# A change to a kernel

A Trainium2 kernel in raw Bass. Each change is traced through the code before it is run; then its result is given, and at the end why.

## The inputs

From the reference program:

~~~python
kernel_name = 'mk_xattn_seq_d2_seqx_r4_7d4b79'
~~~

The reference program's inputs, by name, type and shape:

~~~text
x: float32 [8, 256, 256]
ctx_1024: float32 [8, 256, 256]
mask_BxS_bf1: bool [8, 256]
L0_xattn_Wv: float32 [256, 256]
L0_xattn_bv: float32 [256]
L0_xattn_Wk: float32 [256, 256]
L0_xattn_bk: float32 [256]
L0_xattn_Wq: float32 [256, 256]
L0_xattn_bq: float32 [256]
L0_xattn_Wo: float32 [256, 256]
L0_xattn_bo: float32 [256]
L0_xattn_gamma: float32 [256]
L0_xattn_beta: float32 [256]
L1_xattn_sa_wq: float32 [256, 256]
L1_xattn_sa_wk: float32 [256, 256]
L1_xattn_sa_wv: float32 [256, 256]
L1_xattn_sa_wo: float32 [256, 256]
L1_xattn_ca_wq: float32 [256, 256]
L1_xattn_ca_wk: float32 [256, 256]
L1_xattn_ca_wv: float32 [256, 256]
L1_xattn_ca_wo: float32 [256, 256]
L1_xattn_w1: float32 [256, 1024]
L1_xattn_b1: float32 [1024]
L1_xattn_w2: float32 [1024, 256]
L1_xattn_b2: float32 [256]
L1_xattn_g1: float32 [256]
L1_xattn_be1: float32 [256]
L1_xattn_g2: float32 [256]
L1_xattn_be2: float32 [256]
L1_xattn_g3: float32 [256]
L1_xattn_be3: float32 [256]
~~~

## The kernel

This version passes the check below. Parts that the changes do not touch are left out, as marked.

~~~python
from contextlib import ExitStack
import numpy as np
# ... lines 3 to 8 stand in the diff
ALU = mybir.AluOpType
AX_X = mybir.AxisListType.X
P = 128
B, S, D = 8, 256, 256
H = 16
DH = D // H
FF = 4 * D
T = S // P
KT = D // P
SCALE = float(DH) ** -0.5
# ... lines 19 to 22 left out
NPART = 3
QUADS = H // 4
CLIP_LO, CLIP_HI = float(np.exp(np.float32(-50.0))), float(np.exp(np.float32(50.0)))
def over_batch(engine, step, loop_from=2):
    for b in range(loop_from):
        step(b, b % 2, b == 0, False)
    with engine.Fori(0, (B - 4) // 2) as pair:
        for j in range(2):
            step(pair * 2 + (loop_from + j), (loop_from + j) % 2, False, False)
    for b in range(loop_from + B - 4, B):
        step(b, b % 2, False, b == B - 1)
def after(engine, sem, value):
    if not isinstance(value, int) or value > 0:
        engine.wait_ge(sem, value)
def reached(engine, seen, sem, value):
    if not isinstance(value, int) or value > 0:
        engine.wait_ge(sem, value)
        engine.sem_inc(seen, 1)
class Chain:
    def __init__(self, engine, sem):
        self.engine, self.sem = engine, sem
    def start(self, done):
        self.done = done
    def link(self, ins):
        self.done = self.done + 1
        ins.then_inc(self.sem, 1)
        self.engine.wait_ge(self.sem, self.done)
class Attention:
    def __init__(self, prev, name, q_src, kv_src, out, w, l0=False, masked=False, eps=1e-5):
# ... lines 52 to 55 left out
        self.own_kv = kv_src is None
# ... lines 57 to 60 left out
        self.units = H // self.heads
        self.norm_steps = 4 if masked else 2
        self.ahead = 2 if l0 else 1
        if prev is None:
            self.g0 = self.front0 = self.scores0 = self.norm0 = self.c0 = self.clip0 = 0
        else:
            prev.next = self
            self.g0 = prev.g(B)
            self.front0, self.scores0 = prev.front(B), prev.scores(B)
            self.norm0, self.c0, self.clip0 = prev.norm(B), prev.c(B), prev.clip(B)
    def all_loaded(self, engine):
        engine.wait_ge(self.loaded, 16 * len(self.loads))
    def g(self, b):
        return b + self.g0
    def front(self, b):
        return b * len(self.jobs) + self.front0
    def at(self, b, job):
        return self.front(b) + self.jobs.index(job) + 1
    def scores(self, b):
        return b * self.units + self.scores0
# ... lines 81 to 86 left out
def attention(nc, m, phases, first_needed, now, ffn):
    L0, self_attn, cross1 = phases
# ... lines 89 to 91 left out
    with ExitStack() as ctx:
        def sem(n):
            return ctx.enter_context(nc.semaphore(n))
        x_in, c_in, r_in = sem("x_in"), sem("c_in"), sem("r_in")
        first_in, now_in = sem("first_in"), sem("now_in")
# ... lines 97 to 99 left out
        ident_filled, ident_ready = sem("ident_filled"), sem("ident_ready")
# ... lines 101 to 103 left out
        scores_full, exp_done, clip_done = sem("scores_full"), sem("exp_done"), sem("clip_done")
        max_full, max_done, max_parts = sem("max_full"), sem("max_done"), sem("max_parts")
        maxT_full, maxT_out, max_packed = sem("maxT_full"), sem("maxT_out"), sem("max_packed")
        acc_full, acc_out = sem("acc_full"), sem("acc_out")
        part_h, part_r, part_m, part_l = sem("part_h"), sem("part_r"), sem("part_m"), sem("part_l")
        q_packed, k_packed = sem("q_packed"), sem("k_packed")
        norm_done, resid_ready = sem("norm_done"), sem("resid_ready")
        y_done, var_done, rstd_done = sem("y_done"), sem("var_done"), sem("rstd_done")
        xn_done, xo_done, x_stored = sem("xn_done"), sem("xo_done"), sem("x_stored")
        dve_norm, dve_max, dve_tail, pool_tail = (sem("dve_norm"), sem("dve_max"), sem("dve_tail"),
                                                  sem("pool_tail"))
        stats_seen, load_seen = sem("stats_seen"), sem("load_seen")
        ffn.semaphores(sem)
# ... lines 117 to 134 left out
        def _(sp):
            def load_inputs(ph, b):
                if ph.prev:
                    after(sp, x_stored, ph.prev.g(b) * 16 + 16)
                    sp.sem_inc(load_seen, 1)
                sp.dma_start(m.xin[:], tok(ph.q_src, b)).then_inc(x_in, 16)
                if not ph.own_kv:
                    sp.dma_start(m.cin[:], tok(ph.kv_src, b)).then_inc(c_in, 16)
            def pack(ph, b, packed, parts, groups, first_part, packed_sem):
                for part, made in enumerate((part_h, part_m, part_l)):
                    reached(sp, load_seen, made, ph.g(b) * 2 + first_part)
                    for g in range(len(groups)):
                        if groups[g] == part:
                            sp.dma_start(packed[g * DH:(g + 1) * DH],
                                         parts[:, part]).then_inc(packed_sem, 16)
            def pack_q_k(ph, b, par):
                pack(ph, b, m.qp[par], m.qs, Q_PARTS, 1, q_packed)
                pack(ph, b, m.kp[par], m.ks, K_PARTS, 2, k_packed)
            def load_residual(ph, b):
                reached(sp, load_seen, y_done, ph.g(b))
                sp.dma_start(m.rin[:], tok(ph.q_src, b)).then_inc(r_in, 16)
            def store_x(ph, b):
                reached(sp, load_seen, xo_done, ph.g(b) + 1)
                sp.dma_start(tok(ph.out, b), m.xo[:]).then_inc(x_stored, 16)
            load_inputs(L0, 0)
            for tile, dram in first_needed:
                sp.dma_start(tile, dram).then_inc(first_in, 16)
            for tile, dram in now:
                sp.dma_start(tile, dram).then_inc(now_in, 16)
            sp.dma_start(*m.mask_load).then_inc(mask_in, 16)
            reached(sp, load_seen, front_full, L0.at(0, "c"))
            load_inputs(L0, 1)
            pack_q_k(L0, 0, 0)
            reached(sp, load_seen, front_full, L0.at(1, "c"))
            load_inputs(L0, 2)
            pack_q_k(L0, 1, 1)
            def load_weights(group):
                for tile, dram in group.loads:
                    sp.dma_start(tile, dram).then_inc(group.loaded, 16)
            def step_l0(ph, b, par, first, last):
                front = front_target(ph, b, last)
                if front:
                    reached(sp, load_seen, front_full, front[0].at(front[1], front[0].last_T))
                if last:
                    load_inputs(ph.next, 1)
                elif isinstance(b, int) and b == B - 3:
# ... lines 181 to 183 left out
                for at, group in ((0, self_attn), (B - 3, cross1), (B - 2, ffn)):
                    if isinstance(b, int) and b == at:
                        load_weights(group)
                if not last:
                    reached(sp, load_seen, maxT_out, b + 2)
                    pack_max(b + 1, 1 - par)
                if front:
                    if not last:
                        reached(sp, load_seen, scores_full, ph.scores(b) + ph.units)
                    pack_q_k(*front, target_parity(ph, par, last))
                load_residual(ph, b)
                if not first:
                    store_x(ph, b - 1)
            def pack_max(b, par):
                sp.dma_start(m.qp[par][MAX_ROW:MAX_ROW + NPART], m.maxT[:]).then_inc(max_packed, 16)
            def step_l1(ph, b, par, first, last):
                front = front_target(ph, b, last)
                if isinstance(b, int) and b < 2:
                    if b or not ph.prev.l0:
                        store_x(ph.prev, B - 2 + b)
                else:
                    store_x(ph, b - 2)
                if front:
                    reached(sp, load_seen, scores_full, ph.scores(b))
                    reached(sp, load_seen, front_full, front[0].at(front[1], front[0].last_T))
                    if last:
                        load_inputs(ph.next, 1)
                    elif isinstance(b, int) and b == B - 2:
                        if ph.next:
                            load_inputs(ph.next, 0)
# ... lines 214 to 219 stand in the diff
            load_weights(L0)
            for ph in phases:
# ... lines 222 to 228 stand in the diff
        @block.tensor
        def _(pe):
            def mm(out, lhsT, rhs, k=0, n=1):
                return nc.tensor.matmul(out, lhsT, rhs, start=(k == 0), stop=(k == n - 1))
            def front_bank(ph, b, job):
                after(pe, front_free, ph.at(b, job) - 1)
            def transposes(ph, b, job):
                src = m.xin if job == "x" else m.cin
                front_bank(ph, b, job)
                pe.wait_ge(*((x_in, ph.g(b) * 16 + 16) if job == "x" else (c_in, ph.c(b) * 16 + 16)))
                for t in range(T):
                    for k in range(KT):
                        last = nc.tensor.transpose(m.ps_front[:, k * S + t * P:k * S + (t + 1) * P],
                                                   src[:, t, k * P:(k + 1) * P], m.ident_f[:])
                last.then_inc(front_full, 1)
# ... lines 244 to 247 left out
            def project_qk(ph, b, job):
                front_bank(ph, b, job)
                srcT = m.xT if job == "q" or ph.own_kv else m.cT
                for mt in range(KT):
                    for k in range(KT):
                        last = mm(m.ps_front[:, mt * S:(mt + 1) * S],
                                  ph.w[job][:, k, mt * P:(mt + 1) * P], srcT[:, k, :], k, KT)
                last.then_inc(front_full, 1)
            def project_v(ph, b):
                front_bank(ph, b, "v")
                srcT = m.xT if ph.own_kv else m.cT
                for t in range(T):
                    for k in range(KT):
                        last = mm(m.ps_front[:, t * D:(t + 1) * D], srcT[:, k, t * P:(t + 1) * P],
                                  ph.w["v"][:, k, :], k, KT)
                last.then_inc(front_full, 1)
            def scores(ph, b, par, u):
                if u == 0:
                    pe.wait_ge(q_packed, ph.g(b) * PACK + PACK)
                    pe.wait_ge(k_packed, ph.g(b) * PACK + PACK)
                    if ph.l0:
                        pe.wait_ge(max_packed, b * 16 + 16)
                whole = isinstance(b, int) and b == 0 and u < 2
                after(pe, exp_done, ph.scores(b) + (0 if whole else u - 1))
                rows = ROWS + NPART if ph.l0 else ROWS
                for i in range(ph.heads):
                    h = u * ph.heads + i
                    bank = (u % 2) * ph.heads + i
                    for kt in range(T):
                        last = mm(m.ps_scores[:, bank, kt * S:(kt + 1) * S],
                                  m.kp[par][0:rows, h, kt * P:(kt + 1) * P], m.qp[par][0:rows, h, :])
                last.then_inc(scores_full, 1)
            def max_scores(b, par, u):
                if u == 0:
                    pe.wait_ge(q_packed, b * PACK + PACK)
                    pe.wait_ge(k_packed, b * PACK + PACK)
                    after(pe, maxT_out, b)
                after(pe, max_done, b * NM + u - 1)
                t, h0 = u // (H // 2), 2 * (u % (H // 2))
                for i in range(2):
                    last = mm(m.ps_scores[:, 2 + u % 2, i * S:(i + 1) * S],
                              m.qp[par][0:ROWS, h0 + i, t * P:(t + 1) * P], m.kp[par][0:ROWS, h0 + i, :])
# ... lines 290 to 297 left out
            def attend(ph, b, par, quad):
                if ph.l0:
                    pe.wait_ge(exp_done, ph.scores(b) + 4 * (quad + 1))
                else:
                    pe.wait_ge(clip_done, ph.clip(b) + 2 * (quad + 1))
                if quad == 0:
                    pe.wait_ge(front_free, ph.at(b, "v"))
# ... lines 305 to 312 left out
            def context_rows(ph, b, half):
                tail_bank(ph, b, half)
                pe.wait_ge(acc_out, ph.g(b) * QUADS + 2 * half + 2)
                for t in range(T):
                    for q2 in range(2):
                        at = (t * 2 + q2) * P
# ... lines 319 to 352 left out
            def step_l0(ph, b, par, first, last):
# ... lines 354 to 412 left out
                if first:
                    ph.all_loaded(pe)
            def step_l1(ph, b, par, first, last):
                front, old = front_target(ph, b, last), tail_target(ph, b, first)
                if last and ph.next:
                    ph.next.all_loaded(pe)
                scores(ph, b, par, 0)
# ... lines 420 to 422 left out
                scores(ph, b, par, 1)
                if front and not front[0].own_kv:
                    transposes(*front, "c")
                attend(*old, 1 - par, QUADS - 1)
                if front:
                    project_qk(*front, "q")
                scores(ph, b, par, 2)
# ... lines 430 to 434 left out
                scores(ph, b, par, 3)
                scores(ph, b, par, 4)
                if front:
                    project_v(*front)
                attend(ph, b, par, 1)
                scores(ph, b, par, 5)
                project_out(*old)
                scores(ph, b, par, 6)
                attend(ph, b, par, 2)
# ... lines 444 to 462 stand in the diff
                act.wait_ge(front_full, ph.at(b, job))
                dst = m.xT if job == "x" else m.cT
                nc.scalar.copy(dst[:].rearrange("p k n -> p (k n)"), m.ps_front[:]).then_inc(front_free, 1)
            def high_part(ph, b, job):
                parts, packed = (m.qs, q_packed) if job == "q" else (m.ks, k_packed)
                act.wait_ge(front_full, ph.at(b, job))
                after(act, packed, ph.g(b) * PACK)
                if ph.l0:
                    for mt in range(KT):
                        last = nc.scalar.activation(parts[:, 0, mt, :], m.ps_front[:, mt * S:(mt + 1) * S],
                                                    ACT.Identity, bias=ph.w["b" + job][:, mt:mt + 1])
                else:
                    last = nc.scalar.copy(parts[:, 0].rearrange("p m n -> p (m n)"), m.ps_front[:])
                last.then_inc(part_h, 1)
            def evac_v(ph, b, par):
                act.wait_ge(front_full, ph.at(b, "v"))
                nc.scalar.copy(m.vaug[par][:, :, :, 0:DH],
                               m.ps_front[:].rearrange("p (t h d) -> p t h d", t=T, h=H)).then_inc(front_free, 1)
            def exp(ph, b, u):
                act.wait_ge(scores_full, ph.scores(b) + u + 1)
                quad, at = u * ph.heads // 4, u * ph.heads % 4
                after(act, acc_full, ph.g(b) * QUADS + quad - 1)
                bank = (u % 2) * ph.heads
                out = m.probs[quad % 2][:, at:at + ph.heads].rearrange("p h t n -> p h (t n)")
                nc.scalar.activation(out, m.ps_scores[:, bank:bank + ph.heads, :], ACT.Exp,
                                     scale=SCALE).then_inc(exp_done, 1)
            def evac_acc(ph, b, quad):
                act.wait_ge(acc_full, ph.g(b) * QUADS + quad + 1)
                after(act, tail_full, ph.g(b) * NTAIL - NTAIL + 1 + quad // 2)
                nc.scalar.copy(m.acc[:, quad, :], m.ps_acc[:, quad % 2, 0:S]).then_inc(acc_out, 1)
            def evac_ctxT(ph, b):
                act.wait_ge(tail_full, ph.g(b) * NTAIL + 3)
                nc.scalar.copy(m.ctxT[:].rearrange("p k n -> p (k n)"), m.ps_tail[:]).then_inc(tail_free, 1)
            def evac_maxT(b):
                act.wait_ge(maxT_full, b + 1)
                after(act, max_packed, b * 16)
                nc.scalar.copy(m.maxT[:], m.ps_scores[:, 2, 0:P].bitcast(BF16)[0:NPART * H, :]
# ... lines 500 to 513 left out
            def step_l0(ph, b, par, first, last):
                front, old = front_target(ph, b, last), tail_target(ph, b, first)
                if old:
                    evac_acc(*old, QUADS - 1)
# ... lines 518 to 584 left out
        def _(dve):
# ... lines 586 to 588 left out
            def lower_parts(ph, b, job):
                parts, packed, i = (m.qs, q_packed, 0) if job == "q" else (m.ks, k_packed, 1)
# ... lines 591 to 604 left out
                dve.sem_inc(front_free, 1)
                nc.vector.tensor_copy(parts[:, 1], m.rest[i][:]).then_inc(part_m, 1)
                if not ph.l0:
                    dve.wait_ge(part_m, ph.g(b) * 2 + i + 1)
                    nc.vector.tensor_tensor(parts[:, 2], m.rest[i][:], parts[:, 1],
                                            ALU.subtract).then_inc(part_l, 1)
            def evac_v(ph, b, par):
                dve.wait_ge(front_full, ph.at(b, "v"))
                nc.vector.tensor_tensor(
                    m.vaug[par][:, :, :, 0:DH], m.ps_front[:].rearrange("p (t h d) -> p t h d", t=T, h=H),
                    ph.w["bv"][:].rearrange("p t (h d) -> p t h d", h=H), ALU.add).then_inc(front_free, 1)
# ... lines 616 to 623 left out
            def split_max(b):
# ... lines 625 to 627 left out
                hp, mp, lp = (m.mparts[:, :, c, :] for c in range(NPART))
# ... lines 629 to 631 left out
                nc.vector.tensor_tensor(lp, m.rrest[:], mp, ALU.subtract).then_inc(max_parts, 1)
            def clip(ph, b, u):
                dve.wait_ge(exp_done, ph.scores(b) + u + 1)
                quad, at = u // 2, 2 * (u % 2)
                p = m.probs[quad % 2][:, at:at + 2].rearrange("p h t n -> p (h t n)")
                nc.vector.tensor_scalar(p, p, CLIP_LO, CLIP_HI, ALU.max, ALU.min).then_inc(clip_done, 1)
            def normalise(ph, b, half):
                norm.start(ph.norm(b) + half * ph.norm_steps)
                dve.wait_ge(tail_full, ph.g(b) * NTAIL + half + 1)
# ... lines 641 to 659 left out
                nc.vector.tensor_tensor(
                    out, rowsT[:, :, :, 0:DH],
                    rden[:].rearrange("p t (h o) -> p t h o", o=1).to_broadcast((P, T, H // 2, DH)),
                    ALU.mult).then_inc(norm_done, 1)
                dve.wait_ge(norm_done, ph.g(b) * 2 + half + 1)
                dve.sem_inc(tail_free, 1)
            def add_and_stats(ph, b):
                tail.start(ph.g(b) * 2)
                dve.wait_ge(tail_full, ph.g(b) * NTAIL + 4)
                if ph.l0:
                    dve.wait_ge(resid_ready, b + 1)
# ... lines 671 to 673 left out
                nc.vector.tensor_tensor(m.y[:].rearrange("p t d -> p (t d)"), m.ps_tail[:],
                                        m.rin[:].rearrange("p t d -> p (t d)"), ALU.add).then_inc(y_done, 1)
                dve.wait_ge(y_done, ph.g(b) + 1)
                dve.sem_inc(tail_free, 1)
                nc.vector.bn_stats(m.stats[:, 0, :], m.y[:, 0, :])
                tail.link(nc.vector.bn_stats(m.stats[:, 1, :], m.y[:, 1, :]))
                dve.sem_inc(stats_seen, 1)
                nc.vector.bn_aggr(m.mv[:, 0, :], m.stats[:, 0, :])
                tail.link(nc.vector.bn_aggr(m.mv[:, 1, :], m.stats[:, 1, :]))
                dve.sem_inc(var_done, 1)
            def scale_rows(ph, b):
                dve.wait_ge(rstd_done, ph.g(b) + 1)
                after(dve, xo_done, ph.g(b))
                for t in range(T):
                    last = nc.vector.tensor_scalar(m.xn[:, t, :], m.y[:, t, :], m.mv[:, t, 0:1],
                                                   m.rstd[:, t:t + 1], ALU.subtract, ALU.mult)
                last.then_inc(xn_done, 1)
# ... lines 691 to 712 left out
            def step_l0(ph, b, par, first, last):
                front, old = front_target(ph, b, last), tail_target(ph, b, first)
# ... lines 715 to 731 left out
                if old:
                    add_and_stats(*old)
                    scale_rows(*old)
            def step_l1(ph, b, par, first, last):
                front, old = front_target(ph, b, last), tail_target(ph, b, first)
# ... lines 737 to 742 left out
                clip(ph, b, 2)
                if front:
                    lower_parts(*front, "k")
                clip(ph, b, 3)
                clip(ph, b, 4)
                clip(ph, b, 5)
                add_and_stats(*old)
                clip(ph, b, 6)
                scale_rows(*old)
                clip(ph, b, 7)
# ... lines 753 to 761 stand in the diff
            tail = Chain(pool, pool_tail)
            def low_part(ph, b, job):
                parts, i = (m.qs, 0) if job == "q" else (m.ks, 1)
                pool.wait_ge(part_m, ph.g(b) * 2 + i + 1)
                nc.gpsimd.tensor_tensor(parts[:, 2], m.rest[i][:], parts[:, 1], ALU.subtract).then_inc(part_l, 1)
            def rstd(ph, b):
                tail.start(ph.g(b) * 2)
                pool.wait_ge(var_done, ph.g(b) + 1)
                tail.link(nc.gpsimd.tensor_tensor(m.vare[:], m.mv[:, :, 1], m.eps[ph.eps][:, 0:T], ALU.add))
                nc.gpsimd.tensor_tensor(m.rstd[:], m.vare[:], m.neg_half[:, 0:T], ALU.pow).then_inc(rstd_done, 1)
            def affine(ph, b):
                tail.start(ph.g(b) * 2 + 1)
                pool.wait_ge(xn_done, ph.g(b) + 1)
                tail.link(nc.gpsimd.tensor_tensor(m.xg[:], m.xn[:], ph.w["gamma"][:], ALU.mult))
                after(pool, x_stored, ph.g(b) * 16)
                nc.gpsimd.tensor_tensor(m.xo[:], m.xg[:], ph.w["beta"][:], ALU.add).then_inc(xo_done, 1)
            def residual(ph, b):
                pool.wait_ge(r_in, ph.g(b) * 16 + 16)
                nc.gpsimd.tensor_tensor(m.rin[:], m.rin[:], ph.w["bo"][:], ALU.add).then_inc(resid_ready, 1)
# ... lines 781 to 788 left out
            for par in range(2):
                last = nc.gpsimd.memset(m.kp[par][MAX_ROW:MAX_ROW + NPART], 1.0)
# ... lines 791 to 793 left out
            for b in range(2):
                low_part(L0, b, "q")
                low_part(L0, b, "k")
            def step(ph, b, par, first, last):
                front, old = front_target(ph, b, last), tail_target(ph, b, first)
                if front and front[0].l0:
                    low_part(*front, "q")
                    low_part(*front, "k")
                if old:
                    rstd(*old)
# ... lines 804 to 813 stand in the diff
            ffn.norm(pool)
class Ffn:
    PAIR = 2
# ... lines 817 to 822 stand in the diff
    def all_loaded(self, engine):
# ... lines 824 to 834 stand in the diff
        self.var_done = sem("ffn_var_done")
        self.vare_done = sem("ffn_vare_done")
        self.rstd_done = sem("ffn_rstd_done")
        self.xn_done = sem("ffn_xn_done")
        self.xg_done = sem("ffn_xg_done")
        self.xo_done = sem("ffn_xo_done")
        self.stored = sem("ffn_stored")
    def steps(self, engine, step):
        step(0, True, False)
        with engine.Fori(1, self.NSTEP - 1) as i:
            step(i, False, False)
# ... lines 846 to 852 stand in the diff
        def store(i):
# ... lines 854 to 872 stand in the diff
                for k in range(KT):
                    last = nc.tensor.transpose(m.ps_scores[:, a, k * S + t * P:k * S + (t + 1) * P],
                                               m.f_x[:, a * T + t, k * P:(k + 1) * P], m.ident_f[:])
            last.then_inc(self.xT_full, 1)
# ... lines 877 to 920 stand in the diff
            if not first:
                for f in range(self.FT):
                    self.gelu(act, i, f, False)
# ... lines 924 to 952 stand in the diff
        for a in range(self.PAIR):
            r = nc.gpsimd.tensor_tensor(m.f_r[:, a * T:(a + 1) * T], m.f_x[:, a * T:(a + 1) * T],
                                        self.w["b2"][:], ALU.add)
        r.then_inc(self.resid_ready, 1)
# ... lines 957 to 978 stand in the diff
class Memory:
    pass
def build(nc, a, out):
    with ExitStack() as ctx:
        def sb(name, shape, dt=F32):
            return ctx.enter_context(nc.sbuf_tensor(name, shape, dt))
        def pair(name, shape, dt):
            return [sb(f"{name}{i}", shape, dt) for i in range(2)]
        m = Memory()
        m.ident_f, m.ident_b = sb("ident_f", [P, P]), sb("ident_b", [P, P], BF16)
        m.mask_u8, m.maskf = sb("mask_u8", [P, B, T], U8), sb("maskf", [P, B, T])
        m.neg_half = sb("neg_half", [P, 2 * T])
        m.eps = {1e-6: sb("eps_l0", [P, 2 * T]), 1e-5: sb("eps_l1", [P, 2 * T])}
        m.xin, m.cin, m.rin = sb("xin", [P, T, D]), sb("cin", [P, T, D]), sb("rin", [P, T, D])
# ... lines 993 to 999 stand in the diff
        m.rmax, m.rrest = sb("rmax", [P, T, H]), sb("rmax_rest", [P, T, H])
        m.mparts, m.maxT = sb("max_parts", [P, T, P // H, H], BF16), sb("maxT", [NPART * H, S], BF16)
        m.den, m.den2, m.rden, m.rden2 = (sb(n, [P, T, H // 2]) for n in ("den", "den2", "rden", "rden2"))
        m.ctx, m.ctxT = sb("ctx", [P, T, D]), sb("ctxT", [P, KT, S])
# ... lines 1004 to 1014 stand in the diff
        m.ps_tail = ctx.enter_context(nc.psum_tensor("ps_tail", [P, 512], F32))
        x1 = nc.dram_tensor("x_after_l0", (B, S, D), F32, kind="Internal").ap()
        x2 = nc.dram_tensor("x_after_self", (B, S, D), F32, kind="Internal").ap()
        x3 = nc.dram_tensor("x_after_cross", (B, S, D), F32, kind="Internal").ap()
        def mat(name, dram):
            n = dram.shape[1]
            t = sb(name, [P, dram.shape[0] // P, n])
            return t, (t[:], dram.rearrange("(k p) n -> p k n", p=P))
        def cols(name, vec):
            t = sb(name, [P, vec.shape[0] // P])
            return t, (t[:], vec.rearrange("(m p) -> p m", p=P))
        def row(name, vec):
            t = sb(name, [P, T, D])
            src = vec.rearrange("(o t d) -> o t d", o=1, t=1).to_broadcast((P, T, D))
            return t, (t[:], src)
        def weights(prefix, names, kind_cols=(), kind_rows=()):
            w, loads = {}, []
            for key, name in names:
                w[key], load = mat(f"{prefix}_{key}", a[name])
                loads.append(load)
            for key, name in kind_cols:
                w[key], load = cols(f"{prefix}_{key}", a[name])
                loads.append(load)
            for key, name in kind_rows:
                w[key], load = row(f"{prefix}_{key}", a[name])
                loads.append(load)
            return w, loads
        w0, l0q = weights("l0", [("q", "L0_xattn_Wq")], [("bq", "L0_xattn_bq")])
        w0k, l0 = weights("l0", [("k", "L0_xattn_Wk"), ("v", "L0_xattn_Wv")], [("bk", "L0_xattn_bk")],
                          [("bv", "L0_xattn_bv")])
        w0o, l0o = weights("l0", [("o", "L0_xattn_Wo")], (),
                           [("bo", "L0_xattn_bo"), ("gamma", "L0_xattn_gamma"), ("beta", "L0_xattn_beta")])
        w0.update(w0k)
        w0.update(w0o)
        ws, ls = weights("sa", [(k, f"L1_xattn_sa_w{k}") for k in "qkvo"], (),
# ... lines 1050 to 1057 stand in the diff
        cross0 = Attention(None, "l0", a["x"], ctx_in, x1, w0, l0=True, eps=1e-6)
        self_attn = Attention(cross0, "sa", x1, None, x2, ws, masked=True)
        cross1 = Attention(self_attn, "ca", x2, ctx_in, x3, wc)
        ffn = Ffn(nc, m, x3, out, wf)
        for group, loads in ((cross0, l0o), (self_attn, ls), (cross1, lc), (ffn, lf)):
            group.loads = loads
        attention(nc, m, [cross0, self_attn, cross1], l0q, l0, ffn)
_INS = ["x", "ctx_1024", "mask_BxS_bf1",
        "L0_xattn_Wv", "L0_xattn_bv", "L0_xattn_Wk", "L0_xattn_bk", "L0_xattn_Wq", "L0_xattn_bq",
        "L0_xattn_Wo", "L0_xattn_bo", "L0_xattn_gamma", "L0_xattn_beta",
        "L1_xattn_sa_wq", "L1_xattn_sa_wk", "L1_xattn_sa_wv", "L1_xattn_sa_wo",
        "L1_xattn_ca_wq", "L1_xattn_ca_wk", "L1_xattn_ca_wv", "L1_xattn_ca_wo",
        "L1_xattn_w1", "L1_xattn_b1", "L1_xattn_w2", "L1_xattn_b2",
# ... lines 1071 to 1073 left out
def kernel(**inputs):
# ... lines 1075 to 1080 left out
    for name in _INS:
        v = inputs[name]
        if name in _BY_HEAD_PAIR:
            lead = v.shape[:-1]
            v = _np.moveaxis(_np.reshape(v, lead + (H // 2, 2, DH)), -3, -1).reshape(lead + (D,))
# ... lines 1086 to 1090 left out
    out = nc.dram_tensor("out_0", (B, S, D), F32, kind="ExternalOutput").ap()
# ... lines 1092 to 1094 left out
~~~

## The check

Each version is built for the chip and then run in the instruction-level simulator with its race detector on. The run must end, and the outputs must be finite and agree with the reference within bounds. A version can fail by a data race, a semaphore race, a deadlock, NaN or inf, wrong values, a read of memory that it has not written, or a refusal by the build. The simulator fills memory that was never written with NaN and refuses most reads of bytes that still belong to an earlier tile. The race detector takes semaphore waits and drains, with what follows from them, as order. Queue order serves between TensorE's matmuls and transposes, except in the row-tile case below; on another engine it does not order a compute instruction's write after an earlier compute instruction's read, whatever the distance. It also counts as data races, when nothing orders them, two engines on one PSUM bank and 32-partition quadrant, reads included; two matmuls from different row tiles of one tiling mode into one bank and quadrant; and two Pool instructions in which different Q7 cores both read or both write the same 16 partitions, the cores being counted from each operand's start partition. A wait on an engine's compute instruction covers its earlier compute instructions. Most reads of SBUF or PSUM bytes last written under another tensor's name are refused, padding included.

## Change 1, to the kernel above

~~~diff
--- before.py
+++ after.py
@@ -3,6 +3,7 @@
 import concourse.bass as bass
 from concourse import mybir
 F32 = mybir.dt.float32
+F32R = mybir.dt.float32r
 BF16 = mybir.dt.bfloat16
 U8 = mybir.dt.uint8
 ACT = mybir.ActivationFunctionType
@@ -214,6 +215,8 @@
                     else:
                         load_inputs(ph, b + 2)
                     pack_q_k(*front, target_parity(ph, par, last))
+                if ph is cross1 and isinstance(b, int) and b == B - 2:
+                    ffn.load(sp, load_seen, 0, x_stored, 2 * B)
                 load_residual(ph, b)
             reached(sp, load_seen, maxT_out, 1)
             pack_max(0, 0)
@@ -222,7 +225,6 @@
                 over_batch(sp, lambda *at: (step_l0 if ph.l0 else step_l1)(ph, *at),
                            loop_from=1 if ph.l0 else 2)
             store_x(ph, B - 2)
-            ffn.load(sp, load_seen, 0, x_stored, 2 * B)
             store_x(ph, B - 1)
             ffn.load_and_store(sp, load_seen, x_stored, 2 * B)
             reached(sp, load_seen, x_stored, 16 * 3 * B)
@@ -444,19 +446,24 @@
                 scores(ph, b, par, 7)
             for ph in phases:
                 over_batch(pe, lambda *at: (step_l0 if ph.l0 else step_l1)(ph, *at))
-            ffn.transposes(pe, 0, exp_done, ph.scores(B))
-            ffn.all_loaded(pe)
+            pe.wait_ge(exp_done, ph.scores(B))
+            ffn.transposes(pe, 0)
+            ffn.weights_split(pe)
             context_rows(ph, B - 1, 0)
             attend(ph, B - 1, (B - 1) % 2, QUADS - 1)
             ffn.up(pe, 0, 0, True)
             context_rows(ph, B - 1, 1)
             ffn.up(pe, 0, 1, True)
             context_back(ph, B - 1)
+            pe.wait_ge(acc_out, ph.g(B) * QUADS)
+            ffn.down(pe, 0, 0, True)
             ffn.up(pe, 0, 2, True)
             project_out(ph, B - 1)
+            ffn.down(pe, 0, 1, True)
             for f in range(3, ffn.FT):
                 ffn.up(pe, 0, f, True)
-            ffn.products(pe, acc_out, ph.g(B) * QUADS)
+                ffn.down(pe, 0, f - 1, True)
+            ffn.products(pe)
         @block.scalar
         def _(act):
             def evac_T(ph, b, job):
@@ -753,9 +760,15 @@
             for ph in phases:
                 over_batch(dve, lambda *at: (step_l0 if ph.l0 else step_l1)(ph, *at))
             normalise(ph, B - 1, 0)
+            ffn.low_x(dve, 0)
             normalise(ph, B - 1, 1)
+            ffn.split_h(dve, 0, 0, True)
+            ffn.split_h(dve, 0, 1, True)
             add_and_stats(ph, B - 1)
+            ffn.split_h(dve, 0, 2, True)
             scale_rows(ph, B - 1)
+            for f in range(3, ffn.FT):
+                ffn.split_h(dve, 0, f, True)
             ffn.rows(dve, stats_seen)
         @block.gpsimd
         def _(pool):
@@ -804,10 +817,13 @@
                     affine(*old)
                 if ph.l0:
                     residual(ph, b)
+                for c, at in enumerate((0, 1, B - 2, B - 1)):
+                    if ph is self_attn and isinstance(b, int) and b == at:
+                        ffn.split_weights(pool, c)
             for ph in phases:
                 ph.all_loaded(pool)
                 over_batch(pool, lambda *at: step(ph, *at))
-            ffn.all_loaded(pool)
+            ffn.weights_split(pool)
             ffn.residual(pool, 0)
             rstd(ph, B - 1)
             affine(ph, B - 1)
@@ -817,6 +833,7 @@
     NT = PAIR * T
     FT = FF // P
     NSTEP = B // PAIR
+    PASSES = ((0, 0), (0, 1), (1, 0))
     def __init__(self, nc, m, x_src, out, w):
         self.nc, self.m, self.x_src, self.out, self.w = nc, m, x_src, out, w
         self.name, self.loads, self.loaded = "ffn", [], None
@@ -824,11 +841,13 @@
         engine.wait_ge(self.loaded, 16 * len(self.loads))
     def semaphores(self, sem):
         self.x_in = sem("ffn_x_in")
+        self.w_high, self.w_low = sem("ffn_w_high"), sem("ffn_w_low")
         self.xT_full = sem("ffn_xT_full")
-        self.xT_out = sem("ffn_xT_out")
+        self.x_high, self.x_low = sem("ffn_x_high"), sem("ffn_x_low")
         self.up_full = sem("ffn_up_full")
         self.gelu_done = sem("ffn_gelu_done")
-        self.down_full = sem("ffn_down_full")
+        self.h_high, self.h_low = sem("ffn_h_high"), sem("ffn_h_low")
+        self.down_done = sem("ffn_down_done")
         self.y_done = sem("ffn_y_done")
         self.resid_ready = sem("ffn_resid_ready")
         self.stats_done = sem("ffn_stats_done")
@@ -846,7 +865,20 @@
         step(self.NSTEP - 1, False, True)
     def tok(self, dram, i):
         return dram[bass.ds(i * self.PAIR, self.PAIR)].rearrange("a (t p) d -> p (a t) d", p=P)
+    def split_weights(self, pool, c):
+        nc, m = self.nc, self.m
+        raw = m.f_staged[c][:].rearrange("p a n -> p (a n)")
+        high, low = ((w[:, part, c % 2].rearrange("p a n -> p (a n)") if c >= 2 else w[:, part, c % 2])
+                     for w, part in ((m.f_w[c // 2], 0), (m.f_w[c // 2], 1)))
+        self.all_loaded(pool)
+        nc.gpsimd.tensor_copy(high, raw).then_inc(self.w_high, 1)
+        pool.wait_ge(self.w_high, c + 1)
+        nc.gpsimd.tensor_tensor(low, raw, high.bitcast(F32), ALU.subtract).then_inc(self.w_low, 1)
+    def weights_split(self, engine):
+        engine.wait_ge(self.w_low, 4)
     def load(self, sp, seen, i, x_stored, before):
+        if isinstance(i, int) and i == 0:
+            reached(sp, seen, self.w_low, 4)
         reached(sp, seen, x_stored, (before + i * self.PAIR + self.PAIR) * 16)
         sp.dma_start(self.m.f_x[:], self.tok(self.x_src, i)).then_inc(self.x_in, 16)
     def load_and_store(self, sp, seen, x_stored, before):
@@ -854,19 +886,17 @@
             reached(sp, seen, self.xo_done, i + 1)
             sp.dma_start(self.tok(self.out, i), self.m.f_xo[:]).then_inc(self.stored, 16)
         def step(i, first, last):
+            if not first:
+                store(i - 1)
             if not last:
                 reached(sp, seen, self.xT_full, i * self.PAIR + self.PAIR)
                 reached(sp, seen, self.resid_ready, i + 1)
                 self.load(sp, seen, i + 1, x_stored, before)
-            if not first:
-                store(i - 1)
         self.steps(sp, step)
         store(self.NSTEP - 1)
         reached(sp, seen, self.stored, 16 * self.NSTEP)
-    def transposes(self, pe, i, exp_done=None, all_exps=None):
+    def transposes(self, pe, i):
         nc, m = self.nc, self.m
-        if exp_done is not None:
-            pe.wait_ge(exp_done, all_exps)
         pe.wait_ge(self.x_in, i * 16 + 16)
         for a in range(self.PAIR):
             for t in range(T):
@@ -877,44 +907,52 @@
     def up(self, pe, i, f, first):
         m = self.m
         if f == 0:
-            pe.wait_ge(self.xT_out, i * self.PAIR + self.PAIR)
+            pe.wait_ge(self.x_low, i * self.PAIR + self.PAIR)
         if not (first and f < 2):
             pe.wait_ge(self.gelu_done, i * self.FT + f - 1)
-        for k in range(KT):
-            mm = self.nc.tensor.matmul(m.ps_scores[:, 2 + f % 2, :], self.w["w1"][:, k, f * P:(f + 1) * P],
-                                       m.f_xT[:, k, :], start=(k == 0), stop=(k == KT - 1))
+        products = [(k, wp, xp) for k in range(KT) for wp, xp in self.PASSES]
+        for n, (k, wp, xp) in enumerate(products):
+            mm = self.nc.tensor.matmul(m.ps_scores[:, 2 + f % 2, :], m.f_w1[:, wp, k, f * P:(f + 1) * P],
+                                       m.f_xT[:, xp, k, :], start=(n == 0), stop=(n == len(products) - 1))
         mm.then_inc(self.up_full, 1)
-    def products(self, pe, acc_out, all_out):
-        nc, m, w = self.nc, self.m, self.w
-        pe.wait_ge(acc_out, all_out)
+    def down(self, pe, i, f, first):
+        m = self.m
+        pe.wait_ge(self.h_low, i * self.FT + f + 1)
+        if f == 0 and not first:
+            pe.wait_ge(self.y_done, i * self.PAIR)
+        for t in range(self.NT):
+            for n, (hp, wp) in enumerate(self.PASSES):
+                mm = self.nc.tensor.matmul(m.ps_acc[:, t // T, (t % T) * D:(t % T + 1) * D],
+                                           m.f_h[:, hp, f % 2, t * P:(t + 1) * P], m.f_w2[:, wp, f // 4, f % 4, :],
+                                           start=(f == 0 and n == 0), stop=(f == self.FT - 1 and n == 2))
+        mm.then_inc(self.down_done, 1)
+    def products(self, pe):
         def step(i, first, last):
-            if not first:
-                for f in range(self.FT):
-                    self.up(pe, i, f, False)
-            if not last:
-                self.transposes(pe, i + 1)
-            for t in range(self.NT):
-                if not (first and t < 2):
-                    pe.wait_ge(self.y_done, i * self.NT + t - 1)
-                for f in range(self.FT):
-                    if t == 0:
-                        pe.wait_ge(self.gelu_done, i * self.FT + f + 1)
-                    mm = nc.tensor.matmul(m.ps_acc[:, t % 2, 0:D], m.f_h[:, f, t * P:(t + 1) * P],
-                                          w["w2"][:, f, :], start=(f == 0), stop=(f == self.FT - 1))
-                mm.then_inc(self.down_full, 1)
+            for f in range(1 if not first else self.FT, self.FT):
+                if f == 1:
+                    self.up(pe, i, 0, False)
+                if f == self.FT - 1 and not last:
+                    self.transposes(pe, i + 1)
+                self.up(pe, i, f, False)
+                self.down(pe, i, f - 1, False)
+            if first:
+                self.transposes(pe, 1)
+            self.down(pe, i, self.FT - 1, first)
         self.steps(pe, step)
     def evac_x(self, act, i):
         nc, m = self.nc, self.m
         for a in range(self.PAIR):
             act.wait_ge(self.xT_full, i * self.PAIR + a + 1)
-            nc.scalar.copy(m.f_xT[:, :, a * S:(a + 1) * S],
-                           m.ps_scores[:, a, :].rearrange("p (k n) -> p k n", k=KT)).then_inc(self.xT_out, 1)
+            if a == 0 and not (isinstance(i, int) and i == 0):
+                act.wait_ge(self.up_full, i * self.FT)
+            nc.scalar.copy(m.f_xT[:, 0, :, a * S:(a + 1) * S],
+                           m.ps_scores[:, a, :].rearrange("p (k n) -> p k n", k=KT)).then_inc(self.x_high, 1)
     def gelu(self, act, i, f, first):
         m = self.m
         act.wait_ge(self.up_full, i * self.FT + f + 1)
-        if not first:
-            act.wait_ge(self.down_full, i * self.NT)
-        self.nc.scalar.activation(m.f_h[:, f, :], m.ps_scores[:, 2 + f % 2, :], ACT.Gelu,
+        if not (first and f < 2):
+            act.wait_ge(self.h_low, i * self.FT + f - 1)
+        self.nc.scalar.activation(m.f_g[:, f % 2, :], m.ps_scores[:, 2 + f % 2, :], ACT.Gelu,
                                   bias=self.w["b1"][:, f:f + 1]).then_inc(self.gelu_done, 1)
     def gelus(self, act):
         def step(i, first, last):
@@ -924,29 +962,64 @@
             if not last:
                 self.evac_x(act, i + 1)
         self.steps(act, step)
+    def low_x(self, dve, i):
+        nc, m = self.nc, self.m
+        for a in range(self.PAIR):
+            dve.wait_ge(self.x_high, i * self.PAIR + a + 1)
+            at = slice(a * S, (a + 1) * S)
+            nc.vector.tensor_tensor(m.f_xT[:, 1, :, at], m.ps_scores[:, a, :].rearrange("p (k n) -> p k n", k=KT),
+                                    m.f_xT[:, 0, :, at].bitcast(F32), ALU.subtract).then_inc(self.x_low, 1)
+    def split_h(self, dve, i, f, first):
+        nc, m = self.nc, self.m
+        dve.wait_ge(self.gelu_done, i * self.FT + f + 1)
+        if not (first and f < 2):
+            dve.wait_ge(self.down_done, i * self.FT + f - 1)
+        high, low = m.f_h[:, 0, f % 2, :], m.f_h[:, 1, f % 2, :]
+        nc.vector.tensor_copy(high, m.f_g[:, f % 2, :]).then_inc(self.h_high, 1)
+        dve.wait_ge(self.h_high, i * self.FT + f + 1)
+        nc.vector.tensor_tensor(low, m.f_g[:, f % 2, :], high.bitcast(F32), ALU.subtract).then_inc(self.h_low, 1)
+    def add_residual(self, dve, i, first):
+        nc, m = self.nc, self.m
+        dve.wait_ge(self.down_done, i * self.FT + self.FT)
+        dve.wait_ge(self.resid_ready, i + 1)
+        if not first:
+            dve.wait_ge(self.xo_done, i)
+        for a in range(self.PAIR):
+            nc.vector.tensor_tensor(m.f_y[:, a * T:(a + 1) * T].rearrange("p t d -> p (t d)"), m.ps_acc[:, a, :],
+                                    m.f_r[:, a * T:(a + 1) * T].rearrange("p t d -> p (t d)"),
+                                    ALU.add).then_inc(self.y_done, 1)
+    def stats(self, dve, seen, i):
+        nc, m = self.nc, self.m
+        dve.wait_ge(self.y_done, i * self.PAIR + self.PAIR)
+        for t in range(self.NT):
+            last = nc.vector.bn_stats(m.f_stats[:, t, :], m.f_y[:, t, :])
+        last.then_inc(self.stats_done, 1)
+        dve.wait_ge(self.stats_done, i + 1)
+        dve.sem_inc(seen, 1)
+        for t in range(self.NT):
+            last = nc.vector.bn_aggr(m.f_mv[:, t, :], m.f_stats[:, t, :])
+        last.then_inc(self.var_done, 1)
+    def scale_rows(self, dve, i):
+        nc, m = self.nc, self.m
+        dve.wait_ge(self.rstd_done, i + 1)
+        for t in range(self.NT):
+            xn = nc.vector.tensor_scalar(m.f_y[:, t, :], m.f_y[:, t, :], m.f_mv[:, t, 0:1],
+                                         m.f_rstd[:, t:t + 1], ALU.subtract, ALU.mult)
+        xn.then_inc(self.xn_done, 1)
     def rows(self, dve, seen):
-        nc, m = self.nc, self.m
         def step(i, first, last):
-            dve.wait_ge(self.resid_ready, i + 1)
-            if not first:
-                dve.wait_ge(self.xn_done, i)
-            for t in range(self.NT):
-                dve.wait_ge(self.down_full, i * self.NT + t + 1)
-                nc.vector.tensor_tensor(m.f_y[:, t, :], m.ps_acc[:, t % 2, 0:D], m.f_r[:, t, :],
-                                        ALU.add).then_inc(self.y_done, 1)
-                dve.wait_ge(self.y_done, i * self.NT + t + 1)
-                nc.vector.bn_stats(m.f_stats[:, t, :], m.f_y[:, t, :]).then_inc(self.stats_done, 1)
-                dve.wait_ge(self.stats_done, i * self.NT + t + 1)
-                dve.sem_inc(seen, 1)
-                nc.vector.bn_aggr(m.f_mv[:, t, :], m.f_stats[:, t, :]).then_inc(self.var_done, 1)
-            dve.wait_ge(self.rstd_done, i + 1)
-            if not first:
-                dve.wait_ge(self.xg_done, i)
-            for t in range(self.NT):
-                xn = nc.vector.tensor_scalar(m.f_xn[:, t, :], m.f_y[:, t, :], m.f_mv[:, t, 0:1],
-                                             m.f_rstd[:, t:t + 1], ALU.subtract, ALU.mult)
-            xn.then_inc(self.xn_done, 1)
+            for f in range(self.FT) if not first else ():
+                self.split_h(dve, i, f, False)
+                if f == 0:
+                    self.stats(dve, seen, i - 1)
+                if f == 3:
+                    self.scale_rows(dve, i - 1)
+            if not last:
+                self.low_x(dve, i + 1)
+            self.add_residual(dve, i, first)
         self.steps(dve, step)
+        self.stats(dve, seen, self.NSTEP - 1)
+        self.scale_rows(dve, self.NSTEP - 1)
     def residual(self, pool, i):
         nc, m = self.nc, self.m
         pool.wait_ge(self.x_in, i * 16 + 16)
@@ -957,22 +1030,23 @@
     def norm(self, pool):
         nc, m, w = self.nc, self.m, self.w
         def step(i, first, last):
-            pool.wait_ge(self.var_done, i * self.NT + self.NT)
+            if not last:
+                pool.wait_ge(self.y_done, i * self.PAIR + self.PAIR)
+                self.residual(pool, i + 1)
+            pool.wait_ge(self.var_done, i + 1)
             nc.gpsimd.tensor_tensor(m.f_vare[:], m.f_mv[:, :, 1], m.eps[1e-5][:], ALU.add).then_inc(self.vare_done, 1)
             pool.wait_ge(self.vare_done, i + 1)
             nc.gpsimd.tensor_tensor(m.f_rstd[:], m.f_vare[:], m.neg_half[:], ALU.pow).then_inc(self.rstd_done, 1)
-            if not last:
-                self.residual(pool, i + 1)
             pool.wait_ge(self.xn_done, i + 1)
             for a in range(self.PAIR):
-                g = nc.gpsimd.tensor_tensor(m.f_xg[:, a * T:(a + 1) * T], m.f_xn[:, a * T:(a + 1) * T],
-                                            w["gamma"][:], ALU.mult)
+                y = m.f_y[:, a * T:(a + 1) * T]
+                g = nc.gpsimd.tensor_tensor(y, y, w["gamma"][:], ALU.mult)
             g.then_inc(self.xg_done, 1)
             pool.wait_ge(self.xg_done, i + 1)
             if not first:
                 pool.wait_ge(self.stored, i * 16)
             for a in range(self.PAIR):
-                o = nc.gpsimd.tensor_tensor(m.f_xo[:, a * T:(a + 1) * T], m.f_xg[:, a * T:(a + 1) * T],
+                o = nc.gpsimd.tensor_tensor(m.f_xo[:, a * T:(a + 1) * T], m.f_y[:, a * T:(a + 1) * T],
                                             w["beta"][:], ALU.add)
             o.then_inc(self.xo_done, 1)
         self.steps(pool, step)
@@ -993,7 +1067,6 @@
         m.xT, m.cT = sb("xT", [P, KT, S]), sb("cT", [P, KT, S])
         m.qs, m.ks = sb("q_parts", [P, NPART, KT, S], BF16), sb("k_parts", [P, NPART, KT, S], BF16)
         m.rest = pair("rest", [P, KT, S], F32)
-        m.qp, m.kp = pair("q_packed", [P, H, S], BF16), pair("k_packed", [P, H, S], BF16)
         m.vaug = pair("v_ones", [P, T, H, 32], F32)
         m.probs = pair("probs", [P, 4, T, S], F32)
         m.acc = sb("acc", [P, QUADS, S])
@@ -1004,11 +1077,19 @@
         m.y, m.xn, m.xg, m.xo = (sb(n, [P, T, D]) for n in ("y", "xn", "xg", "xo"))
         m.stats, m.mv = sb("stats", [P, T, 6]), sb("mv", [P, T, 2])
         m.vare, m.rstd = sb("vare", [P, T]), sb("rstd", [P, T])
-        m.f_x, m.f_r, m.f_y, m.f_xn, m.f_xg, m.f_xo = (
-            sb(f"f_{n}", [P, 2 * T, D]) for n in ("x", "r", "y", "xn", "xg", "xo"))
-        m.f_xT, m.f_h = sb("f_xT", [P, KT, 2 * S]), sb("f_h", [P, FF // P, 2 * S])
+        m.f_x, m.f_r, m.f_y, m.f_xo = (sb(f"f_{n}", [P, 2 * T, D]) for n in ("x", "r", "y", "xo"))
+        m.f_staged = m.f_x, m.f_r, m.f_y, m.f_xo
+        m.f_w1 = sb("f_w1", [P, 2, KT, FF], F32R)
+        m.f_w2 = sb("f_w2", [P, 2, 2, FF // P // 2, D], F32R)
+        m.f_w = m.f_w1, m.f_w2
         m.f_stats, m.f_mv = sb("f_stats", [P, 2 * T, 6]), sb("f_mv", [P, 2 * T, 2])
         m.f_vare, m.f_rstd = sb("f_vare", [P, 2 * T]), sb("f_rstd", [P, 2 * T])
+        with ExitStack() as packed:
+            m.qp, m.kp = ([packed.enter_context(nc.sbuf_tensor(f"{n}_packed{i}", [P, H, S], BF16))
+                           for i in range(2)] for n in "qk")
+        m.f_xT = sb("f_xT", [P, 2, KT, 2 * S], F32R)
+        m.f_h = sb("f_h", [P, 2, 2, 2 * S], F32R)
+        m.f_g = sb("f_g", [P, 2, 2 * S])
         m.ps_scores = ctx.enter_context(nc.psum_tensor("ps_scores", [P, 4, 512], F32))
         m.ps_acc = ctx.enter_context(nc.psum_tensor("ps_acc", [P, 2, 512], F32))
         m.ps_front = ctx.enter_context(nc.psum_tensor("ps_front", [P, 512], F32))
@@ -1050,8 +1131,14 @@
                          [("gamma", "L1_xattn_g1"), ("beta", "L1_xattn_be1")])
         wc, lc = weights("ca", [(k, f"L1_xattn_ca_w{k}") for k in "qkvo"], (),
                          [("gamma", "L1_xattn_g2"), ("beta", "L1_xattn_be2")])
-        wf, lf = weights("ff", [("w1", "L1_xattn_w1"), ("w2", "L1_xattn_w2")], [("b1", "L1_xattn_b1")],
+        wf, lf = weights("ff", (), [("b1", "L1_xattn_b1")],
                          [("b2", "L1_xattn_b2"), ("gamma", "L1_xattn_g3"), ("beta", "L1_xattn_be3")])
+        w1, w2 = a["L1_xattn_w1"], a["L1_xattn_w2"]
+        for c in range(4):
+            half = bass.ds((c % 2) * 4 * P, 4 * P)
+            src = w1[(c % 2) * P:(c % 2 + 1) * P].rearrange("p (a n) -> p a n", n=D) if c < 2 else (
+                w2[half].rearrange("(a p) n -> p a n", p=P))
+            lf.append((m.f_staged[c][:], src))
         m.mask_load = m.mask_u8[:], a["mask_BxS_bf1"].rearrange("b (t p) -> p b t", p=P)
         ctx.enter_context(nc.allow_non_contiguous_dma(reason="biases and the mask are laid out once"))
         ctx_in = a["ctx_1024"]
~~~

### Trace

1. Hunks in order.
 - `F32R` is added.
 - SP issues `ffn.load(…, 0, …)` in cross1's step B-2 instead of at the end.
 - PE interleaves `up` and `down`, and waits on `exp_done`, `weights_split` and `acc_out`.
 - DVE adds `low_x` and `split_h`; Pool adds `split_weights` at self-attention b = 0, 1, 6, 7.
 - `Ffn` gains `w_high/w_low`, `x_high/x_low`, `h_high/h_low` and `down_done`, while `xT_out` and `down_full` go. `down` uses `ps_acc[:, t // T, (t % T) * D:…]`, and `rows` and `norm` are regrouped.
 - Memory: `f_staged` aliases four Python names, `f_w1`/`f_w2` are new, `qp`/`kp` move into `with ExitStack() as packed`, and `f_xT`, `f_h`, `f_g` are taken after it closes.
 - `w1`/`w2` load into the staged tensors.

2. Early load of f_x. At cross1 b = 6, SP waits `w_low >= 4` and `x_stored >= (16+2)*16 = 288`. L0 and self-attention make 16 stores; cross1's own stores 0 to 4 are issued by `store_x(ph, b - 2)` up to this step. `w_low` reaches 4 in Pool's self-attention step 7. No cycle is seen, and the wait on 4 also orders the reuse of the staged `f_x`.

3. Do the weight halves fit their views? For c < 2, `f_staged[c]` is [P,4,256], flat 1024, and `w[:, part, c % 2]` of `f_w1` is [P,1024]. For c = 2, 3 the view is [P,4,256] flattened to 1024. `f_w2[:, wp, f // 4, f % 4, :]` matches rows f*128 onward. Low follows high through `pool.wait_ge(self.w_high, c + 1)`. `f_r`, `f_y` and `f_xo` are next written after `weights_split(pool)` or later waits, so the staging is sound.

4. `split_h` and `gelu` at f = 0, 1, 2, 7: `gelu` 2 waits `h_low >= 1`, which frees `f_g[0]`; `split_h` 2 waits `down_done >= 1`, which frees `f_h[…,0]`. PE order is up 0, 1, down 0, up 2, down 1, up 3, down 2 and so on; `up` 2 waits `gelu_done >= 1`. The tail is down 7 in `products`. Nothing waits on itself.

5. Accumulation in `ps_acc`. With T = 2, t = 0 takes bank 0 columns 0–255 and t = 1 takes bank 0 columns 256–511, both on 128 partitions. At f = 0, t = 0: n = 0 has start, n = 1 and 2 add. Then t = 1, n = 0 also has `start=(f == 0 and n == 0)`. The Trainium skill's PSUM page says a `first_mm` matmul clears the written bits of the whole 2 KiB bank on the quadrants it writes. The bits of t = 0's columns are therefore clear. At f = 1, t = 0, n = 0 runs without start, finds the bit clear, and overwrites the f = 0 sum. The same happens to t = 2 in bank 1. t = 1 and t = 3 keep theirs. If the run reaches this point, half of the token rows lose one eighth of the hidden layer: finite but wrong.

6. Space and addresses. Before `packed` the printed tensors total about 113,264 B per partition. `packed` is four times 16*256*2 = 8192, so 32,768 B. `f_xT` is 2*2*512*4 = 8192, `f_h` 8192, `f_g` 4096: 20,480 B. The weight tensors made later are L0 16,384 + 16, self-attention 12,288, cross 12,288 and ffn 6144 + 32: 47,152 B. With reuse it is at most 113,264 + 20,480 + 47,152 = 180,896 B, which fits.

7. Which bytes do the later tensors take? Leaving the `packed` context deallocates its tensors. With the freed 32 KiB filled in order, `f_xT` lies on q_packed0, `f_h` on q_packed1 and `f_g` on the first half of k_packed0. PSUM and DRAM tensors follow, and then `mat`, `cols` and `row` call `sb` again. The remaining 12,288 B, the second half of k_packed0 and all of k_packed1, are free to the allocator, and L0's q, bq, k, v, bk, bv, o and the start of bo fill them. No printed line holds those bytes back.

8. Is that overlap ordered? `f_xT`, `f_h` and `f_g` are used only after `pe.wait_ge(exp_done, ph.scores(B))` and what follows, so their overlap closes. The L0 weights do not share that timing. `first_needed` loads l0_q by `sp.dma_start(tile, dram)` at the start, while Pool runs `nc.gpsimd.memset(m.kp[par][MAX_ROW:MAX_ROW + NPART], 1.0)` across the full H*S row on three partitions. l0_q covers all 128 partitions, so DMA and Pool both write those bytes, and no printed wait joins them (part of Pool's preamble is left out). Then `pack_q_k` writes `m.kp[par]` over L0 matrices that PE still reads for later batches through `ph.w[job]`; SP waits only on `front_full` of earlier jobs and the part semaphores. This is an unordered conflict in the first batches, long before any ffn matmul. The same bytes would also be read under another name.

9. Remaining places. `stats` and `scale_rows` wait `y_done`, `stats_done` and `rstd_done`; `add_residual` waits `xo_done >= i` before rewriting `f_y`, closing Pool's in-place use. `residual(i + 1)` waits `y_done >= 2i + 2`, so `f_r` is free. `evac_x` waits `up_full >= 8i` before overwriting `f_xT`.

10. Weighing. Two faults remain. The weights placed on k_packed conflict from the first microseconds, given an allocator that hands out freed bytes; the second start per bank makes wrong sums only at the end. The earlier is forecast to be reported first, as a data race between L0 weight accesses and writes of k_packed. Were the weights placed elsewhere, wrong values from step 5 would follow.

Verdict before the run: it fails with a data race (chance of passing: 4 in 100).

### Result

The version failed with a data race.

~~~text
RaceCondition: Single-core race (core 0)
WRITE(k_packed0) without proper synchronization with prior op WRITE(l0_q) that updates first_in to 16, but this WRITE only waited on first_in >= 0. The prior op is SDMA packets on HWDGE queue of SP (qSPDynamicHW) engines 0,1,2,3,4,5,6,7,8,9,10,11,12,13,14,15 (#2 on engine 0).
Prior Instruction I-54 :  SP DMACopy out=[dt.float32@l0_q_set:[[512, 128], [256, 2], [1, 256]]] in=[dt.float32@in_L0_xattn_Wq_set:[[256, 128], [32768, 2], [1, 256]]] queue=qSPDynamicHW mode=Copy oob_is_err=True cce_op=AluOpType.bypass single_packet=False ant_dge_precooked=True  update:S[first_in]+=16
Current Instruction I-8584 :  PL Memset wait:S[ident_ready]>=1 out=[dt.bfloat16@k_packed0_set+393216:[[4096, 3], [1, 4096]]] mode=Const constant=16256 
Prior Instruction Traceback:
  File 
~~~

## Trying a fix

Steps 7 and 8 found this fault: Pool's memset I-8584 of k_packed0 waits only for ident_ready, never for first_in 16 of I-54's l0_q write. The packed block has to follow every weight allocation. Step 5's second start per ps_acc bank is mended too. The traceback is cut.

~~~diff
--- before.py
+++ after.py
@@ -925,5 +925,6 @@
                 mm = self.nc.tensor.matmul(m.ps_acc[:, t // T, (t % T) * D:(t % T + 1) * D],
                                            m.f_h[:, hp, f % 2, t * P:(t + 1) * P], m.f_w2[:, wp, f // 4, f % 4, :],
-                                           start=(f == 0 and n == 0), stop=(f == self.FT - 1 and n == 2))
+                                           start=(f == 0 and n == 0 and t % T == 0),
+                                           stop=(f == self.FT - 1 and n == 2))
         mm.then_inc(self.down_done, 1)
     def products(self, pe):
@@ -1085,10 +1086,4 @@
         m.f_stats, m.f_mv = sb("f_stats", [P, 2 * T, 6]), sb("f_mv", [P, 2 * T, 2])
         m.f_vare, m.f_rstd = sb("f_vare", [P, 2 * T]), sb("f_rstd", [P, 2 * T])
-        with ExitStack() as packed:
-            m.qp, m.kp = ([packed.enter_context(nc.sbuf_tensor(f"{n}_packed{i}", [P, H, S], BF16))
-                           for i in range(2)] for n in "qk")
-        m.f_xT = sb("f_xT", [P, 2, KT, 2 * S], F32R)
-        m.f_h = sb("f_h", [P, 2, 2, 2 * S], F32R)
-        m.f_g = sb("f_g", [P, 2, 2 * S])
         m.ps_scores = ctx.enter_context(nc.psum_tensor("ps_scores", [P, 4, 512], F32))
         m.ps_acc = ctx.enter_context(nc.psum_tensor("ps_acc", [P, 2, 512], F32))
@@ -1140,4 +1135,10 @@
                 w2[half].rearrange("(a p) n -> p a n", p=P))
             lf.append((m.f_staged[c][:], src))
+        with ExitStack() as packed:
+            m.qp, m.kp = ([packed.enter_context(nc.sbuf_tensor(f"{n}_packed{i}", [P, H, S], BF16))
+                           for i in range(2)] for n in "qk")
+        m.f_xT = sb("f_xT", [P, 2, KT, 2 * S], F32R)
+        m.f_h = sb("f_h", [P, 2, 2, 2 * S], F32R)
+        m.f_g = sb("f_g", [P, 2, 2 * S])
         m.mask_load = m.mask_u8[:], a["mask_BxS_bf1"].rearrange("b (t p) -> p b t", p=P)
         ctx.enter_context(nc.allow_non_contiguous_dma(reason="biases and the mask are laid out once"))
~~~

The weights now have their own bytes; only `f_xT`, `f_h` and `f_g` reuse the packed ones, behind the wait for all exps. The peak is 113,264 + 47,152 + 32,768 = 193,184 B of about 208 KiB. In each `ps_acc` bank the even token tile clears the bits, the odd one overwrites where they are clear, and later products add. The remaining risk is a fault in left-out lines or in the new float32r chain that the early race hid. Chance of passing: 77 in 100.

The patched version stopped with an error in the simulator.

~~~text
RuntimeError: I-4509: start=False matmul into ps_acc outside an open accumulation group in that PSUM bank (none started, already stopped, or the data belongs to another group): missing start=True?
~~~

### A second try, on top of the first

The run shows that the first fault is gone: the packed block's race no longer appears, and the fault of step 5, which it hid, shows, because that part of the first patch fell short. I-4509 is a `start=False` matmul into `ps_acc` with no open group of its own. `down` keeps two sums in one bank, since `t // T` sends t = 0 and 1 to bank 0. The patch left the odd tile no start, and at f = 7 the even tile's stop comes before the odd tile's last products. A start per tile would instead clear its neighbour's bits. Each of the four sums that run over f needs a bank of its own. `ps_scores` is taken, so `ps_front` and `ps_tail` join the two `ps_acc` banks, once their last attention readers have finished.

~~~diff
--- before.py
+++ after.py
@@ -457,7 +457,9 @@
             context_back(ph, B - 1)
             pe.wait_ge(acc_out, ph.g(B) * QUADS)
-            ffn.down(pe, 0, 0, True)
             ffn.up(pe, 0, 2, True)
             project_out(ph, B - 1)
+            pe.wait_ge(front_free, ph.front(B))
+            pe.wait_ge(y_done, ph.g(B))
+            ffn.down(pe, 0, 0, True)
             ffn.down(pe, 0, 1, True)
             for f in range(3, ffn.FT):
@@ -916,6 +918,9 @@
                                        m.f_xT[:, xp, k, :], start=(n == 0), stop=(n == len(products) - 1))
         mm.then_inc(self.up_full, 1)
+    def sums(self):
+        m = self.m
+        return m.ps_acc[:, 0, 0:D], m.ps_acc[:, 1, 0:D], m.ps_front[:, 0:D], m.ps_tail[:, 0:D]
     def down(self, pe, i, f, first):
-        m = self.m
+        m, sums = self.m, self.sums()
         pe.wait_ge(self.h_low, i * self.FT + f + 1)
         if f == 0 and not first:
@@ -923,7 +928,7 @@
         for t in range(self.NT):
             for n, (hp, wp) in enumerate(self.PASSES):
-                mm = self.nc.tensor.matmul(m.ps_acc[:, t // T, (t % T) * D:(t % T + 1) * D],
+                mm = self.nc.tensor.matmul(sums[t],
                                            m.f_h[:, hp, f % 2, t * P:(t + 1) * P], m.f_w2[:, wp, f // 4, f % 4, :],
-                                           start=(f == 0 and n == 0 and t % T == 0),
+                                           start=(f == 0 and n == 0),
                                            stop=(f == self.FT - 1 and n == 2))
         mm.then_inc(self.down_done, 1)
@@ -986,8 +991,8 @@
         if not first:
             dve.wait_ge(self.xo_done, i)
-        for a in range(self.PAIR):
-            nc.vector.tensor_tensor(m.f_y[:, a * T:(a + 1) * T].rearrange("p t d -> p (t d)"), m.ps_acc[:, a, :],
-                                    m.f_r[:, a * T:(a + 1) * T].rearrange("p t d -> p (t d)"),
-                                    ALU.add).then_inc(self.y_done, 1)
+        for t, total in enumerate(self.sums()):
+            y = nc.vector.tensor_tensor(m.f_y[:, t, :], total, m.f_r[:, t, :], ALU.add)
+            if t % T == T - 1:
+                y.then_inc(self.y_done, 1)
     def stats(self, dve, seen, i):
         nc, m = self.nc, self.m
~~~

Every tile's start and stop now act on a bank that holds no other sum. PE waits for `front_free`, `acc_out` and the attention `y_done` before the first product, and `y_done` still rises by two per ffn step, after all four banks are read. Moving `down` 0 behind `project_out` adds no cycle: DVE runs `split_h` 0 and 1 and `add_and_stats` without it, and `split_h` 2 follows. Left-out scalar code and unreached float32r work remain the risks. Chance of passing: 80 in 100.

The patched version passed the check.

The run confirms that no race, refusal or wrong value remains, though the patched version was not run on a chip. It cures the fault but orders more than needed: `down` 0 gives up its place before `up` 2 and `project_out`, and takes two more waits. "Each of the four sums … needs a bank of its own" is false: sums in disjoint columns of one bank need only one start there. With that start, and one stop on the bank's last product, the simulator would probably pass too, so the `stop=` condition was another place to mend. That "the fault of step 5 … shows" is false as well, since the first patch had taken the second start away. By the rule for the written bits, the first patch already gave right sums on a chip, so the second answers only the simulator's refusal.

## Why change 1 failed

Rule, from the code and the message: bytes handed out again need every use under the old name ordered before the new. In the kernel before change 1, `pair("q_packed", …)` and `pair("k_packed", …)` came from `sb`, which held their bytes to the end. A chip would be harmed by the overlap: either order destroys weights or the ones, and the Trainium skill's architecture page calls unsynchronised access to one memory a real hazard.

The second rule concerns sums that stay open together in one PSUM bank and the same quadrants. Only the first matmul there may start, because a start clears the written bits of the whole bank in the quadrants it writes; a sum in other columns then overwrites where its bits are clear. The simulator's message also refuses a product without a start where the bank's group is "already stopped", so a stop should come with the last product of the bank. On a chip a stop has no effect, by the skill's PSUM page, so there only the second start does harm. Before the change, `ps_acc[:, t % 2, 0:D]` held one sum per bank, finished before the next began.

The trace in hindsight. The forecast was right. Steps 7 and 8 decided it, and they hold. The result settles step 7's open assumption that the allocator hands the freed bytes out again, and step 8's left-out Pool preamble: the memset shows only the `ident_ready` wait.

Step 5's second fault, the second `start` in each `ps_acc` bank, was never run to its effect, since the race came first and the first try already took that start away. What the first try met was probably the early stop, which step 5 did not consider; the message lists three cases and does not say which product I-4509 is. Steps 5 and 10 also expected finite wrong values if the run got that far. That holds for a chip, but the simulator would probably have refused a product there before any values were compared. The patched version has neither, with one sum in each of four banks.

To carry over. When a change frees a buffer at build time so that later tensors reuse its bytes, list the tensors allocated after the release, in order and in bytes, and check that waits order the first write of each one that takes freed bytes after the last use of the buffer that held them.
